# A change to a kernel

A Trainium2 kernel in raw Bass. Each change is traced through the code before it is run; then its result is given, and at the end why.

## The inputs

From the reference program:

~~~python
kernel_name = 'mk_early_fusion_d2_tok_img256_r4_3bea68'
~~~

The reference program's inputs, by name, type and shape:

~~~text
x: float32 [8, 3, 128, 128]
txt: float32 [8, 128, 64]
L0_tok_Wp: float32 [768, 64]
L0_tok_bp: float32 [64]
L0_tok_W1: float32 [2, 64]
L0_tok_b1: float32 [64]
L0_tok_W2: float32 [64, 64]
L0_tok_b2: float32 [64]
L0_attn_W_alpha: float32 [64, 64]
L0_attn_W_beta: float32 [64, 64]
L0_attn_W_unary: float32 [64, 64]
L0_attn_b_unary: float32 [64]
L0_attn_W_r: float32 [64, 64]
L0_ffn_ln1_w: float32 [64]
L0_ffn_ln2_w: float32 [64]
L0_ffn_wq: float32 [64, 64]
L0_ffn_wk: float32 [32, 64]
L0_ffn_wv: float32 [32, 64]
L0_ffn_wo: float32 [64, 64]
L0_ffn_router_w: float32 [8, 64]
L0_ffn_w1: float32 [8, 170, 64]
L0_ffn_w2: float32 [8, 64, 170]
L0_ffn_w3: float32 [8, 170, 64]
L1_attn_Wt: float32 [64, 32]
L1_attn_Wx: float32 [32, 64]
L1_attn_bh: float32 [32]
L1_attn_Wa: float32 [32, 1]
L1_attn_ba: float32 [1]
L1_ffn_Wr: float32 [64, 8]
L1_ffn_br: float32 [8]
L1_ffn_W1: float32 [8, 64, 128]
L1_ffn_b1: float32 [8, 128]
L1_ffn_W2: float32 [8, 128, 64]
L1_ffn_b2: float32 [8, 64]
L1_ffn_gamma: float32 [64]
L1_ffn_beta: float32 [64]
~~~

## The kernel

This version passes the check below. Parts that the changes do not touch are left out, as marked.

~~~python
from contextlib import ExitStack
import numpy as np
import concourse.bass as bass
from concourse import mybir
ALU = mybir.AluOpType
ACT = mybir.ActivationFunctionType
F32 = mybir.dt.float32
BF16 = mybir.dt.bfloat16
X = mybir.AxisListType.X
B = 8
CH, HW, PS = 3, 128, 16
NPS = HW // PS
NPATCH = NPS * NPS
TXT = 128
N = NPATCH + TXT
D = 64
P = N // 2
NT = 2 * B
TOK = B * N
KC = CH * PS * PS // 128
PAIRS = B // 2
CW = 2 * N
NH, NKV, HD = 4, 2, 16
NE, HID = 8, 170
HALL = NE * HID
MT = -(-HALL // 128)
MPAD = MT * 128
U = 32
IB = 128 // U
NCH = P // IB
RND = 8
FE = 128
CAP = float(-(-TOK * 5 // (4 * 8)))
NEG = -1e30
QK = (5, 0)
FILLS = 13
RSQ = {}
_at = 0
for _name, _n in (("z1", PAIRS), ("z2", PAIRS), ("xn", 1), ("xr", 1), ("z3", PAIRS), ("z4", PAIRS), ("y", PAIRS)):
    RSQ[_name] = _at
    _at += _n
W64 = {}
_at = 0
for _name, _n in (("Wa", D), ("Wb", D), ("Wu", D + 1), ("WrT", D), ("ln1", 1), ("ln2", 1),
                  ("q", 128), ("k", 128), ("ks", 128), ("v", NKV * HD),
# ... lines 46 to 52 left out
for _name, _n in (("ident", 128), ("qtab", N), ("cos", N), ("sin", N), ("head", NH), ("rank", NE), ("wo", D),
                  ("w2", MT * D), ("was", RND * U), ("ba", 1), ("bh", 1), ("gamma", D), ("beta", D),
                  ("e2", NE * D)):
# ... lines 56 to 58 left out
def early_fusion(nc, patches, wpatch, txt, w64_d, e1row, tok66, tok3, c128_d, b2_d, idb_d, sel_d, rep_d, mask_d, hot_d, out):
    qrows = nc.dram_tensor("qrows", (2, B, 3, P, U), BF16, kind="Internal").ap()
    with ExitStack() as ctx:
        def sb(name, shape, dt=F32):
            return ctx.enter_context(nc.sbuf_tensor(name, shape, dt))
        S = {n: ctx.enter_context(nc.semaphore(n)) for n in (
            "ld_x", "ld_txt", "ld_w64", "ld_row", "ld_c", "ld_tok", "ld_b", "ld_b2", "ld_hot", "st_q", "ld_q0", "ld_q", "st_out",
            "filled", "gc_ready", "gt_ready", "lnw_ready", "rep_ready",
            "dve", "ctr", "var", "veps", "rstd", "fo",
            "hid_mm", "hid", "emb_mm", "emb", "embT", "h0",
            "gmm",
            "z1", "zT_mm", "zT", "gv_mm", "v_sb", "zv_mm", "zv", "p_mm", "p_sb", "lo_mm", "hz1", "h1",
            "xn", "z2", "xT_mm", "xT", "v_mm", "vall", "qk_mm", "rope_cs", "keys", "headq", "vb", "s_mm", "nmax", "p_exp", "pnorm",
            "pt_mm", "pt_sb", "y_mm", "y_sb", "pr_mm", "x2",
            "xr", "rT_mm", "rT", "lg_mm", "lg_max", "lg_exp", "wp3", "wT_mm", "wT", "up_mm", "silu", "bw", "hh",
            "dn_mm", "ym", "ymT_mm", "h2",
            "z3", "aT_mm", "aT", "q_mm", "k_mm", "qp", "kb", "kp", "bld_mm", "tanh", "al_mm", "al_sb", "amax", "aexp", "pn",
            "pt2_mm", "pt2", "c_mm", "h3",
            "z4", "fT_mm", "fT", "msum", "rl_mm", "rl_max", "rl_exp", "ld_mm", "r2max", "r2exp", "e2exp",
            "wd", "zb", "wdT_mm", "wdT", "b2w_mm", "dg", "wB_mm", "bB_mm", "wbc", "w2s", "e1_mm", "gelu", "e2_mm", "oT",
            "o_mm", "y_out")}
        w64 = sb("w64", [128, NW64])
        c128 = sb("c128", [128, NC128])
        xP = sb("xP", [128, KC, B * NPATCH])
        wpT = sb("wpT", [128, KC, D])
        t66 = sb("t66", [D + 2, D])
# ... lines 85 to 90 left out
        GT = sb("GT", [D, D])
        GC = sb("GC", [128, 2 * D])
        def w(name, lo=0, hi=None):
            at, n = W64[name]
            return w64[:, at + lo:at + (n if hi is None else hi)]
        def c(name):
            at, n = C128[name]
            return c128[:, at:at + n]
        ident = c("ident")
        H = sb("H", [P, NT, D])
        Z = sb("Z", [P, NT, D])
        Y = sb("Y", [P, NT, D])
        XN = sb("XN", [P, NT, D])
        HZ = sb("HZ", [P, NT, D])
        V = XN
        stat = sb("stat", [P, NT, 6])
        mv = sb("mv", [P, NT, 2])
        rstd = sb("rstd", [P, NT])
        mhalf = sb("mhalf", [P, NT])
        r2 = sb("r2", [P, NT])
        dg = sb("dg", [P, NT])
        TA = sb("TA", [128, TOK])
        TB = sb("TB", [128, TOK])
        embS = sb("embS", [D, B * NPATCH])
        ZV = sb("ZV", [D, B * D])
        PB = sb("PB", [128, B, D])
        Vall = sb("Vall", [P, NT, NKV, 2 * HD])
        Vb = sb("Vb", [P, 4, NKV, 2 * HD])
        headq = sb("headq", [128, NH, CW])
        SP_ = sb("SP_", [128, 2, 2, NH, 3 * P])
# ... lines 121 to 124 left out
        PT = SP_[0:P, 1]
        yT = sb("yT", [128, CW])
        ones = sb("ones", [128, 128])
# ... lines 128 to 136 left out
        QA = up_sb[:, :, :, :].rearrange("p a b n -> p (a b n)")[:, 0:TOK]
# ... lines 138 to 142 left out
        RH = sb("RH", [3 * U + 6, B, 2, N], BF16)
        LQ_ = sb("LQ_", [128, B, NCH, 128], BF16)
        LQ = LQ_[0:3 * U + 6]
        TH = SP_[:, :, :, :, :].rearrange("p a b c d -> p (a b c d)")[:, 0:12 * CW].rearrange("p (s j n) -> p s j n", s=4, j=3)
        AL = headq[:, 0, :].rearrange("p (a n) -> p a n", a=2)
# ... lines 148 to 150 left out
        rt = sb("rt", [B, 16, NE])
        rs = sb("rs", [B, 24])
        wdT = sb("wdT", [NE, B])
        b2w = sb("b2w", [B, D])
        dgw = Vall[0:B].rearrange("p t k e -> p (t k e)")[:, 0:B * (NE + D)]
        wBC = sb("wBC", [128, B, NE])
        bBC = HZ[:, 8:16, :]
        W2S = SP_[:, :, :, :, :].rearrange("p a b c d -> p (a b c d)")[:, 0:B * NE * D].rearrange(
            "p (b e d) -> p b e d", b=B, e=NE)
        G1 = LQ_[:, :, :, :].rearrange("p b c q -> p (b c q)").bitcast(F32).rearrange(
            "p (g e n) -> p g e n", g=PAIRS, e=NE)
        oT = headq[:, 2, :].rearrange("p (s n) -> p s n", s=2)
        ps = ctx.enter_context(nc.psum_tensor("ps", [128, 8, 512], F32))
        def bank(i, rows, *dims):
            n = 1
            for x in dims:
                n *= x
            v = ps[0:rows, i, 0:n]
            if len(dims) == 2:
                v = v.rearrange("p (a b) -> p a b", a=dims[0])
            if len(dims) == 3:
                v = v.rearrange("p (a b c) -> p a b c", a=dims[0], b=dims[1])
            return v
        def mm(out_, lhsT, rhs, start=True, stop=True, **k):
            return nc.tensor.matmul(out_, lhsT, rhs, start=start, stop=stop, **k)
        def bc(ap, n):
            return ap.unsqueeze(2).to_broadcast([ap.shape[0], ap.shape[1], n])
        def after(eng, name, n):
            if not isinstance(n, int) or n > 0:
                eng.wait_ge(S[name], n)
        block = ctx.enter_context(nc.Block())
        @block.sync
        def _(sp):
            for k in range(KC):
                sp.dma_start(xP[:, k, :], patches[:, k, :]).then_inc(S["ld_x"], 16)
            sp.dma_start(c128[:, :], c128_d).then_inc(S["ld_c"], 16)
            sp.wait_ge(S["qp"], 1)
            for half in range(2):
                sp.dma_start(qrows[half].rearrange("b a p u -> p (b a) u"),
                             qp[:, half, :, :, :].rearrange("p b a u -> p (b a) u")).then_inc(S["st_q"], 16)
            sp.wait_ge(S["st_q"], 32)
            for b in range(B):
                for half in range(2):
                    row = 3 * U + 3 * half
                    sp.dma_start(LQ[row:row + 3, b, :, :].rearrange("o c q -> o (c q)"),
                                 qrows[half, b].rearrange("a p u -> a (p u)")).then_inc(S["ld_q" if b else "ld_q0"], 16)
            for g in range(PAIRS):
                sp.wait_ge(S["y_out"], g + 1)
                for i in range(2):
                    sp.dma_start(out[2 * g:2 * g + 2, i * P:(i + 1) * P, :].rearrange("b p d -> p b d"),
                                 Y[:, 4 * g + i:4 * g + 4:2, :]).then_inc(S["st_out"], 16)
            sp.wait_ge(S["st_out"], 32 * PAIRS)
        @block.gpsimd
        def _(pool):
            pool.dma_start(idb[:, :], idb_d).then_inc(S["ld_b"], 16)
            pool.dma_start(rep[:, :], rep_d).then_inc(S["ld_b"], 16)
            pool.dma_start(sel[:, :], sel_d).then_inc(S["ld_b"], 16)
            pool.dma_start(mask[:, :], mask_d).then_inc(S["ld_b"], 16)
            pool.dma_start(RH[3 * U:3 * U + 6, :, :, :], hot_d).then_inc(S["ld_hot"], 16)
            fills = [(w64[D:128, :], 0.0), (GC[D:128, :], 0.0), (PB[D:128, :, :], 0.0), (TB[D:128, :], 0.0),
                     (ms[D:128, :], 0.0), (TA[D:128, :], 0.0),
                     (TA[D:D + 1, :], 1.0), (TB[D:D + 1, :], 1.0), (ms[D:D + 1, :], 1.0), (hid[D:D + 2, :], 1.0),
                     (ones[:, :], 1.0), (mhalf[:, :], -0.5), (Vall[:, :, :, :], 0.0)]
            for n, (ap, value) in enumerate(fills):
                if n:
                    pool.wait_ge(S["filled"], n)
                nc.gpsimd.memset(ap, value).then_inc(S["filled"], 1)
            pool.wait_ge(S["filled"], FILLS)
            pool.dma_start(w64[D:D + 1, W64["e1"][0]:NW64], e1row).then_inc(S["ld_row"], 16)
            def rsqrt(n, out_, in_, eps):
                pool.wait_ge(S["var"], n)
                nc.gpsimd.tensor_scalar(out_, in_, eps, None, ALU.add).then_inc(S["veps"], 1)
                pool.wait_ge(S["veps"], n)
                half = mhalf[:, 0:out_.shape[1]]
                nc.gpsimd.tensor_tensor(out_, out_, half, ALU.pow).then_inc(S["rstd"], 1)
            def layer_rstd(name, c):
                rsqrt(RSQ[name] + c + 1, rstd[:, 4 * c:4 * c + 4], mv[:, 4 * c:4 * c + 4, 1], 1e-5)
            for g in range(PAIRS):
                layer_rstd("z1", g)
            pool.wait_ge(S["z1"], PAIRS)
            nc.gpsimd.tensor_tensor(HZ[:, :, :], H[:, :, :], Z[:, :, :], ALU.add).then_inc(S["hz1"], 1)
            for g in range(PAIRS):
                layer_rstd("z2", g)
            rsqrt(RSQ["xn"] + 1, r2[:, :], r2[:, :], 1e-6)
            for g in range(PAIRS):
                pool.wait_ge(S["rope_cs"], g + 1)
                nc.gpsimd.tensor_tensor(TB[:, g * CW:(g + 1) * CW], kcs[:, 0, :], kcs[:, 1, :], ALU.add
                                        ).then_inc(S["keys"], 1)
            def head_queries(g):
                after(pool, "s_mm", g * 2)
                nc.gpsimd.tensor_tensor(headq[:, :, :], QA[:, bass.ds(g * CW, CW)].unsqueeze(1).to_broadcast([128, NH, CW]),
                                        bc(c("head"), CW), ALU.mult).then_inc(S["headq"], 1)
            pool.wait_ge(S["keys"], PAIRS)
            head_queries(0)
            with pool.Fori(1, PAIRS) as g:
                head_queries(g)
            rsqrt(RSQ["xr"] + 1, r2[:, :], r2[:, :], 1e-6)
            for name in ("z3", "z4", "y"):
                for g in range(PAIRS):
                    layer_rstd(name, g)
        @block.scalar
        def _(act):
            act.dma_start(wpT[:, :, :], wpatch).then_inc(S["ld_tok"], 16)
            act.dma_start(t66[:, :], tok66).then_inc(S["ld_tok"], 16)
            act.dma_start(t3[:, :], tok3).then_inc(S["ld_tok"], 16)
            act.dma_start(w64[0:D, :], w64_d).then_inc(S["ld_w64"], 16)
            act.dma_start(H[NPATCH:P, 0:NT:2, :], txt[:, 0:P - NPATCH, :].rearrange("b p d -> p b d")
# ... lines 258 to 270 left out
            def feature_major(dst, done, ready):
                for g in range(PAIRS):
                    act.wait_ge(done, g + 1)
                    nc.scalar.copy(dst[0:D, g * CW:(g + 1) * CW], bank(g, D, CW)).then_inc(ready, 1)
# ... lines 275 to 313 left out
            def silus(g):
                for m in range(MT):
                    rows = min(128, HALL - 128 * m)
                    act.wait_ge(S["up_mm"], g * MT + (m + 1))
                    after(act, "bw", g * MT + max(m - 1, 0))
                    nc.scalar.activation(silu[0:rows, m % 2, :], ps[0:rows, 3 * (m % 2), 0:CW],
                                         ACT.Silu).then_inc(S["silu"], 1)
                    if m == 1 and not isinstance(g, int):
                        out_ready(g - 1)
            def out_ready(g):
                act.wait_ge(S["dn_mm"], g * MT + MT)
                nc.scalar.copy(ym[:, :], bank(6, 128, N)).then_inc(S["ym"], 1)
# ... lines 326 to 334 left out
            def softmax_exp(b):
                act.wait_ge(S["amax"], b + 1)
                nc.scalar.activation(AL[:, 0, :], AL[:, 0, :], ACT.Exp, bias=ast[:, 0, 1:2], accum_out=ast[:, 0, 2:3])
                nc.scalar.activation(AL[0:64, 1, :], AL[0:64, 1, :], ACT.Exp, bias=ast[0:64, 1, 1:2],
                                     accum_out=ast[0:64, 1, 2:3]).then_inc(S["aexp"], 1)
            def tanhs(b):
                for r in range(RND):
                    act.wait_ge(S["bld_mm"], b * RND + (r + 1))
                    after(act, "al_mm", b * RND + (r - 3))
                    nc.scalar.activation(TH[:, r % 4, :, :], ps[:, 3 * (r % 2):3 * (r % 2) + 3, 0:CW],
                                         ACT.Tanh).then_inc(S["tanh"], 1)
                    if r == 3 and b > 0:
                        softmax_exp(b - 1)
            tanhs(0)
            for b in range(1, B):
                tanhs(b)
            softmax_exp(B - 1)
            feature_major(TA, S["fT_mm"], S["fT"])
            def gelus(g):
                for e in range(NE):
                    act.wait_ge(S["e1_mm"], g * NE + (e + 1))
                    nc.scalar.activation(G1[:, g, e, :], ps[:, e % 4, 0:CW], ACT.Gelu).then_inc(S["gelu"], 1)
            act.wait_ge(S["rl_max"], 1)
            nc.scalar.activation(rt[:, 1, :], rt[:, 0, :], ACT.Exp, accum_out=rs[:, 1:2]).then_inc(S["rl_exp"], 1)
            gelus(0)
            act.wait_ge(S["r2max"], 1)
            nc.scalar.activation(rt[:, 4, :], rt[:, 3, :], ACT.Exp, accum_out=rs[:, 3:4]).then_inc(S["r2exp"], 1)
            gelus(1)
            act.wait_ge(S["e2exp"], 1)
            nc.scalar.activation(rs[:, 11:12], rs[:, 10:11], ACT.Exp).then_inc(S["e2exp"], 1)
            gelus(2)
            act.wait_ge(S["wdT_mm"], 1)
            nc.scalar.copy(wdT[:, :], bank(5, NE, B)).then_inc(S["wdT"], 1)
            act.wait_ge(S["b2w_mm"], 1)
            nc.scalar.copy(b2w[:, :], bank(6, B, D)).then_inc(S["wdT"], 1)
            gelus(3)
            act.wait_ge(S["bB_mm"], 1)
            nc.scalar.copy(bBC[:, :, :], bank(7, P, B, D)).then_inc(S["wbc"], 1)
            for g in range(PAIRS):
                act.wait_ge(S["e2_mm"], g + 1)
                after(act, "o_mm", g - 1)
                nc.scalar.copy(oT[:, g % 2, :], bank(4 + g % 2, 128, N)).then_inc(S["oT"], 1)
        @block.vector
        def _(dve):
            count = [0]
            def link(ins, base=0):
                count[0] += 1
                ins.then_inc(S["dve"], 1)
                dve.wait_ge(S["dve"], base + count[0])
            V_ = nc.vector
            def stats(src, name, g):
                for t in range(4 * g, 4 * g + 4):
                    last = V_.bn_stats(stat[:, t, :], src[:, t, :])
                link(last)
                for t in range(4 * g, 4 * g + 4):
                    last = V_.bn_aggr(mv[:, t, :], stat[:, t, :])
                last.then_inc(S["var"], 1)
            def centre(src, dst, name, g):
                dve.wait_ge(S["var"], RSQ[name] + g + 1)
                t = slice(4 * g, 4 * g + 4)
                V_.tensor_tensor(dst[:, t, :], src[:, t, :], bc(mv[:, t, 0], D), ALU.subtract).then_inc(S["ctr"], 1)
            def scaled(dst, name, g):
                dve.wait_ge(S["rstd"], RSQ[name] + g + 1)
                dve.wait_ge(S["ctr"], CTR[name] + g + 1)
                t = slice(4 * g, 4 * g + 4)
                return V_.tensor_tensor(dst[:, t, :], dst[:, t, :], bc(rstd[:, t], D), ALU.mult)
            CTR = {name: k * PAIRS for k, name in enumerate(("z1", "z2", "z3", "z4", "y"))}
            def norm(src, dst, name, done, chunks=range(PAIRS)):
                ready = []
                for g in chunks:
                    stats(src, name, g)
                    centre(src, dst, name, g)
                    if ready:
                        scaled(dst, name, ready[-1]).then_inc(S[done], 1)
                    ready.append(g)
                scaled(dst, name, ready[-1]).then_inc(S[done], 1)
# ... lines 411 to 420 left out
            dve.wait_ge(S["h0"], 1)
            dve.wait_ge(S["ld_txt"], 32)
            norm(H, Z, "z1", "z1")
            dve.wait_ge(S["z1"], PAIRS)
            for q in range(PAIRS):
                dve.wait_ge(S["v_sb"], q + 1)
# ... lines 427 to 434 left out
                                        ALU.subtract)
            link(last)
            dve.wait_ge(S["hz1"], 1)
            V_.scalar_tensor_tensor(H[:, :, :], Y[:, :, :], 1.0 / N, HZ[:, :, :], ALU.mult, ALU.add).then_inc(S["h1"], 1)
            dve.wait_ge(S["h1"], 1)
            norm(H, Z, "z2", "z2")
            dve.wait_ge(S["z2"], PAIRS)
            link(V_.tensor_tensor(r2[:, :], rstd[:, :], rstd[:, :], ALU.mult))
            V_.tensor_tensor(r2[:, :], r2[:, :], mv[:, :, 1], ALU.mult).then_inc(S["var"], 1)
            dve.wait_ge(S["rstd"], RSQ["xn"] + 1)
            V_.tensor_tensor(XN[:, :, :], Z[:, :, :], bc(r2[:, :], D), ALU.mult).then_inc(S["xn"], 1)
            for g in range(PAIRS):
                dve.wait_ge(S["qk_mm"], g + 1)
                after(dve, "keys", g)
                for j, (dst, tab) in enumerate(((QA[:, g * CW:(g + 1) * CW], "qtab"), (kcs[:, 0, :], "cos"),
                                                (kcs[:, 1, :], "sin"))):
                    last = V_.tensor_tensor(dst.rearrange("p (i n) -> p i n", i=2),
                                            ps[:, QK[g % 2] + j, 0:CW].rearrange("p (i n) -> p i n", i=2),
                                            c(tab).unsqueeze(1).to_broadcast([128, 2, N]), ALU.mult)
                last.then_inc(S["rope_cs"], 1)
            def maxima(g, i, base=0):
                dve.wait_ge(S["s_mm"], g * 2 + (i + 1))
                V_.tensor_reduce(nmx[:, i, 0, :], ps[0:P, 4 * i:4 * i + 4, 0:P], axis=X, op=ALU.max)
                link(V_.tensor_reduce(nmx[:, i, 1, :], ps[0:P, 4 * i:4 * i + 4, P:3 * P], axis=X, op=ALU.max), base)
                V_.tensor_scalar(nmx[:, i, :, :], nmx[:, i, :, :], -(HD ** -0.5), None, ALU.mult).then_inc(S["nmax"], 1)
            def divide(g, i, base=0):
                dve.wait_ge(S["p_exp"], g * 2 + (i + 1))
                link(V_.reciprocal(asum[:, i, :, :], asum[:, i, :, :]), base)
                V_.tensor_tensor(Pex[:, i, :, 0:P], Pex[:, i, :, 0:P], bc(asum[:, i, 0, :], P), ALU.mult)
                V_.tensor_tensor(Pex[:, i, :, P:3 * P], Pex[:, i, :, P:3 * P], bc(asum[:, i, 1, :], N),
                                 ALU.mult).then_inc(S["pnorm"], 1)
            def residual(g, i):
                dve.wait_ge(S["pr_mm"], g * 2 + (i + 1))
                V_.tensor_tensor(Y[:, bass.ds(g * 4 + 2 * i, 2), :], bank(4 * i + 2, P, 2, D),
                                 Z[:, bass.ds(g * 4 + 2 * i, 2), :], ALU.add).then_inc(S["x2"], 1)
# ... lines 470 to 472 left out
            CHB = 4
            def attend(g):
                count[0] = b0
                base = g * CHB
                divide(g, 0, base)
                divide(g, 1, base)
                for i in range(2):
                    residual(g, i)
                    maxima(g + 1, i, base)
                assert count[0] - b0 == CHB
# ... lines 483 to 493 left out
            V_.tensor_scalar(r2[:, :], r2[:, :], 1.0 / D, None, ALU.mult).then_inc(S["var"], 1)
            dve.wait_ge(S["rstd"], RSQ["xr"] + 1)
            V_.tensor_tensor(XN[:, :, :], Y[:, :, :], bc(r2[:, :], D), ALU.mult).then_inc(S["xr"], 1)
# ... lines 497 to 505 left out
            def first_max(src, dst, s):
                link(V_.tensor_reduce(s, src, axis=X, op=ALU.max))
                link(V_.tensor_tensor(dst, src, bc(s, NE), ALU.is_equal))
                link(V_.tensor_tensor(dst, dst, rank, ALU.mult))
                link(V_.tensor_reduce(s, dst, axis=X, op=ALU.max))
                link(V_.tensor_tensor(dst, dst, bc(s, NE), ALU.is_equal))
# ... lines 512 to 520 left out
            def split3(src, hi, mid, lo, rest):
                link(V_.tensor_copy(hi, src))
                link(V_.tensor_tensor(rest, src, hi, ALU.subtract))
                link(V_.tensor_copy(mid, rest))
                return V_.tensor_tensor(lo, rest, mid, ALU.subtract)
            split3(pr[:, :, :], wp3[:, :, 0, :], wp3[:, :, 1, :], wp3[:, :, 2, :], lg[:, :, :]).then_inc(S["wp3"], 1)
            def add_mixture(g):
                dve.wait_ge(S["ymT_mm"], g + 1)
                V_.tensor_tensor(H[:, bass.ds(g * 4, 4), :].rearrange("p (i h) d -> p i h d", i=2),
                                 H[:, bass.ds(g * 4, 4), :].rearrange("p (i h) d -> p i h d", i=2),
                                 bank(7, P, 2, 2, D).rearrange("p h i d -> p i h d"), ALU.add).then_inc(S["h2"], 1)
# ... lines 532 to 563 left out
                def seen(ap):
                    return ap[:, cols].rearrange("p (b n) -> p b n", b=2)
# ... lines 566 to 620 left out
            V_.tensor_scalar(rt[:, 2, :], rt[:, 1, :], rs[:, 1:2], None, ALU.mult).then_inc(S["wd"], 1)
# ... lines 622 to 631 left out
            def first_max8(src, dst, s):
                link(V_.tensor_reduce(s, src, axis=X, op=ALU.max))
                link(V_.tensor_scalar(dst, src, s, None, ALU.is_equal))
                link(V_.tensor_tensor(dst, dst, c("rank")[0:B], ALU.mult))
                link(V_.tensor_reduce(rs[:, 4:5], dst, axis=X, op=ALU.max))
                link(V_.tensor_scalar(dst, dst, rs[:, 4:5], None, ALU.is_equal))
# ... lines 638 to 643 left out
            link(V_.scalar_tensor_tensor(rt[:, 11, :], rt[:, 10, :], rs[:, 11:12], rt[:, 8, :], ALU.mult, ALU.add))
            link(V_.reciprocal(rs[:, 12:13], rs[:, 12:13]))
            V_.tensor_scalar(rt[:, 12, :], rt[:, 11, :], rs[:, 12:13], None, ALU.mult).then_inc(S["wd"], 1)
            dve.wait_ge(S["wd"], 2)
            eye = ident[0:B, 0:B]
            V_.tensor_tensor(dgw[:, 0:B * NE].rearrange("p (b e) -> p b e", b=B),
                             rt[:, 12, :].unsqueeze(1).to_broadcast([B, B, NE]), bc(eye, NE), ALU.mult)
            dve.wait_ge(S["wdT"], 2)
            V_.tensor_tensor(dgw[:, B * NE:].rearrange("p (b e) -> p b e", b=B),
                             b2w[:, :].unsqueeze(1).to_broadcast([B, B, D]), bc(eye, D), ALU.mult).then_inc(S["dg"], 1)
            dve.wait_ge(S["wB_mm"], 1)
            V_.tensor_copy(wBC[:, :, :], bank(6, 128, B, NE)).then_inc(S["wbc"], 1)
            dve.wait_ge(S["wbc"], 2)
            for i in range(B):
                V_.tensor_tensor(W2S[:, i, :, :], c("e2").rearrange("p (e d) -> p e d", e=NE),
                                 bc(wBC[:, i, :], D), ALU.mult).then_inc(S["w2s"], 1)
                if i == 1:
                    V_.tensor_tensor(Z[:, :, :].rearrange("p (b h) d -> p b h d", h=2),
                                     Z[:, :, :].rearrange("p (b h) d -> p b h d", h=2),
                                     bBC.unsqueeze(2).to_broadcast([P, B, 2, D]), ALU.add)
                    V_.tensor_tensor(H[:, :, :], H[:, :, :], c("beta")[0:P].unsqueeze(1).to_broadcast([P, NT, D]),
                                     ALU.add).then_inc(S["zb"], 1)
            dve.wait_ge(S["zb"], 1)
            def last_norm(g):
                t = slice(4 * g, 4 * g + 4)
                link(scaled(Y, "y", g))
                link(V_.tensor_tensor(Y[:, t, :], Y[:, t, :], c("gamma")[0:P].unsqueeze(1).to_broadcast([P, 4, D]),
                                      ALU.mult))
                V_.tensor_tensor(Y[:, t, :], Y[:, t, :], H[:, t, :], ALU.add).then_inc(S["y_out"], 1)
            for g in range(PAIRS):
                dve.wait_ge(S["o_mm"], g + 1)
                V_.tensor_tensor(Y[:, 4 * g:4 * g + 4, :].rearrange("p (i h) d -> p i h d", i=2),
                                 Z[:, 4 * g:4 * g + 4, :].rearrange("p (i h) d -> p i h d", i=2),
                                 bank(6 + g % 2, P, 2, 2, D).rearrange("p h i d -> p i h d"), ALU.add).then_inc(S["fo"], 1)
                dve.wait_ge(S["fo"], g + 1)
                stats(Y, "y", g)
                centre(Y, Y, "y", g)
                if g:
                    last_norm(g - 1)
            last_norm(PAIRS - 1)
        @block.tensor
        def _(pe):
            pe.wait_ge(S["ld_tok"], 48)
            mm(bank(0, D, NPATCH), t3[:, 0:D], t3[:, D:]).then_inc(S["hid_mm"], 1)
            pe.wait_ge(S["ld_w64"], 16)
            mm(bank(1, D, D), w("Wa")[0:D], w("Wb")[0:D])
            mm(bank(2, D + 1, D), w("Wu")[0:D], w("WrT")[0:D])
            mm(bank(3, D, D), w("Wb")[0:D], w("Wa")[0:D]).then_inc(S["gmm"], 1)
            for k in range(KC):
                pe.wait_ge(S["ld_x"], 16 * KC) if k == 0 else None
                mm(bank(4, D, B * NPATCH), wpT[:, k, :], xP[:, k, :], start=(k == 0), stop=False)
            pe.wait_ge(S["hid"], 1)
            pe.wait_ge(S["filled"], FILLS)
            mm(bank(4, D, B, NPATCH), t66[:, :], hid[:, :].unsqueeze(1).to_broadcast([D + 2, B, NPATCH]),
               start=False, stop=True).then_inc(S["emb_mm"], 1)
            pe.wait_ge(S["emb"], 1)
            pe.wait_ge(S["ld_c"], 16)
            for b in range(B):
                last = nc.tensor.transpose(bank(5, NPATCH, B, D)[:, b, :], embS[:, b * NPATCH:(b + 1) * NPATCH],
                                           ident[0:D, 0:D])
            last.then_inc(S["embT"], 1)
            def transposes(src, ready, done, each=True):
                for g in range(PAIRS):
                    pe.wait_ge(ready, g + 1 if each else 1)
                    for t in range(4):
                        last = nc.tensor.transpose(bank(g, D, 4, P)[:, t, :], src[:, 4 * g + t, :], ident[0:P, 0:P])
                    last.then_inc(done, 1)
# ... lines 711 to 728 left out
            for q in range(2):
                for t in range(8):
                    a = (8 * q + t) * P
                    last = mm(bank(2 + q, P, 8, D)[:, t, :], TA[:, a:a + P], PB[:, (8 * q + t) // 2, :])
                last.then_inc(S["lo_mm"], 1)
            pe.wait_ge(S["lnw_ready"], 1)
            transposes(XN, S["xn"], S["xT_mm"], each=False)
            pe.wait_ge(S["xT"], PAIRS)
            pe.wait_ge(S["ld_b"], 64)
            for g in range(PAIRS):
                for t in range(4 * g, 4 * g + 4):
                    last = mm(bank(4, P, NT, NKV * HD)[:, t, :], TB[:, t * P:(t + 1) * P], w("v"))
                if g == PAIRS - 1:
                    last.then_inc(S["v_mm"], 1)
                after(pe, "rope_cs", g - 1)
                for j, name in enumerate(("q", "k", "ks")):
                    last = mm(ps[:, QK[g % 2] + j, 0:CW], w(name), TB[:, g * CW:(g + 1) * CW])
                last.then_inc(S["qk_mm"], 1)
            def scores(g, i):
                if i == 0:
                    pe.wait_ge(S["headq"], g + 1)
                after(pe, "x2", g * 2 + (i - 1))
                for h in range(NH):
                    for t in range(2):
                        a = i * N + t * P
                        mm(ps[0:P, 4 * i + h, t * P:t * P + (t + 1) * P], headq[:, h, a:a + P],
                           TB[:, bass.ds(g * CW + i * N, (t + 1) * P)], stop=False, skip_group_check=True)
                        last = mm(ps[0:P, 4 * i + h, 2 * t * P:(2 * t + 1) * P], idb[0:P, 0:P], mask[:, :],
                                  start=False, skip_group_check=True)
                last.then_inc(S["s_mm"], 1)
            def probs_to_keys(g, i):
                pe.wait_ge(S["pnorm"], g * 2 + (i + 1))
                for h in range(NH):
                    for at in (0, P, 2 * P):
                        last = nc.tensor.transpose(ps[0:P, 4 * i + h, at:at + P], Pex[:, i, h, at:at + P],
                                                   ident[0:P, 0:P])
                last.then_inc(S["pt_mm"], 1)
# ... lines 766 to 784 left out
            def attend(g):
                probs_to_keys(g, 0)
                weigh(g, 0)
                probs_to_keys(g, 1)
                scores(g + 1, 0)
                weigh(g, 1)
                scores(g + 1, 1)
# ... lines 792 to 809 left out
            def up(g, m):
                rows = min(128, HALL - 128 * m)
                bk = 3 * (m % 2)
                before = g * MT + max(m - 1, 0)
                rhs = TA[:, bass.ds(g * CW, CW)]
                after(pe, "silu", before)
                mm(ps[0:rows, bk, 0:CW], w("w1", 128 * m, 128 * m + rows), rhs)
                after(pe, "bw", before)
                mm(ps[0:rows, bk + 1, 0:CW], w("w3", 128 * m, 128 * m + rows), rhs)
            def spread_weights(g, m):
                rows = min(128, HALL - 128 * m)
                mm(ps[0:rows, 3 * (m % 2) + 2, 0:CW], sel[:, 128 * m:128 * m + rows],
                   wT[:, bass.ds(g * CW, CW)]).then_inc(S["up_mm"], 1)
            def down(g, m):
                rows = min(128, HALL - 128 * m)
                pe.wait_ge(S["hh"], g * MT + (m + 1))
                if m == 0:
                    after(pe, "ym", g)
                w2 = c("w2").rearrange("p (m d) -> p m d", m=MT)[0:rows, m, :]
                for i in range(2):
                    last = mm(ps[64 * i:64 * i + 64, 6, 0:N], w2, hh[0:rows, m % 2, i * N:(i + 1) * N],
                              start=(m == 0), stop=(m == MT - 1), skip_group_check=True)
                last.then_inc(S["dn_mm"], 1)
            def to_tokens(g):
                pe.wait_ge(S["ym"], g + 1)
                for t in range(2):
                    last = nc.tensor.transpose(bank(7, P, 2, 2 * D)[:, t, :], ym[:, t * P:(t + 1) * P], ident)
                last.then_inc(S["ymT_mm"], 1)
# ... lines 838 to 869 left out
            def build(b, r):
                after(pe, "tanh", b * RND + (r - 1))
                for j in range(3):
                    last = mm(ps[:, 3 * (r % 2) + j, 0:CW],
                              LQ[:, bass.ds(b, 1), RND * j + r, :].rearrange("p o q -> p (o q)"),
                              RH[:, bass.ds(b, 1), :, :].rearrange("p o s n -> p (o s n)"))
                last.then_inc(S["bld_mm"], 1)
            def contract(b, r):
                pe.wait_ge(S["tanh"], b * RND + (r + 1))
                if r == 0:
                    after(pe, "al_sb", b)
                for j in range(3):
                    for s in range(2):
                        n = j + 3 * s
                        last = mm(ps[32 * (n % 4):32 * (n % 4) + 32, 6, N * (n // 4):N * (n // 4) + N], was[:, r, :],
                                  TH[:, r % 4, j, s * N:(s + 1) * N], start=(r == 0 and n < 4), stop=(r == RND - 1),
                                  skip_group_check=True)
                last.then_inc(S["al_mm"], 1)
            def keys_first(b):
                pe.wait_ge(S["pn"], b + 1)
                for t in range(2):
                    nc.tensor.transpose(bank(7, P, 2, N)[:, t, 0:128], AL[:, 0, t * P:(t + 1) * P], ident)
                    last = nc.tensor.transpose(bank(7, P, 2, N)[:, t, 128:N], AL[0:64, 1, t * P:(t + 1) * P],
                                               ident[0:64, 0:64])
                last.then_inc(S["pt2_mm"], 1)
            def values(b):
                pe.wait_ge(S["pt2"], b + 1)
                for q in range(2):
                    for t in range(2):
                        last = mm(bank(7, P, 2, D)[:, q, :], PT2[:, t, q * P:(q + 1) * P],
                                  Z[:, bass.ds(b * 2 + t, 1), :].rearrange("p o d -> p (o d)"),
                                  start=(t == 0), stop=(t == 1))
                last.then_inc(S["c_mm"], 1)
            def image(b):
# ... lines 904 to 908 left out
                if b == 1:
                    pe.wait_ge(S["ld_q"], 32 * (B - 1))
                for r in range(RND):
                    build(b, r)
# ... lines 913 to 922 left out
                image(b)
            contract(B - 1, RND - 2)
            contract(B - 1, RND - 1)
            keys_first(B - 1)
            values(B - 1)
            transposes(Z, S["z4"], S["fT_mm"])
            def hidden(g):
                for e in range(NE):
                    after(pe, "gelu", g * NE + (e - 3))
                    mm(ps[:, e % 4, 0:CW], w("e1", e * FE, (e + 1) * FE), TA[:, g * CW:(g + 1) * CW]
                       ).then_inc(S["e1_mm"], 1)
            pe.wait_ge(S["ld_row"], 16)
            pe.wait_ge(S["msum"], 1)
            mm(bank(4, B, NE), ms[:, :], w("wr")).then_inc(S["rl_mm"], 1)
            hidden(0)
            pe.wait_ge(S["wd"], 1)
            mm(bank(5, B, NE), ones[0:B, 0:B], rt[:, 2, :]).then_inc(S["ld_mm"], 1)
            hidden(1)
            hidden(2)
            pe.wait_ge(S["wd"], 2)
            nc.tensor.transpose(bank(5, NE, B), rt[:, 12, :], ident[0:B, 0:B]).then_inc(S["wdT_mm"], 1)
            pe.wait_ge(S["wdT"], 1)
            pe.wait_ge(S["ld_b2"], 16)
            mm(bank(6, B, D), wdT[:, :], b2s[:, :]).then_inc(S["b2w_mm"], 1)
            hidden(3)
            pe.wait_ge(S["dg"], 1)
            mm(bank(6, 128, B * NE), ones[0:B, :], dgw[:, 0:B * NE]).then_inc(S["wB_mm"], 1)
            mm(bank(7, P, B * D), ones[0:B, 0:P], dgw[:, B * NE:]).then_inc(S["bB_mm"], 1)
            pe.wait_ge(S["wbc"], 2)
            def mix(g):
                after(pe, "oT", g - 1)
                for i in range(2):
                    pe.wait_ge(S["w2s"], g * 2 + i + 1)
                    for e in range(NE):
                        last = mm(ps[64 * i:64 * i + 64, 4 + g % 2, 0:N], W2S[:, 2 * g + i, e, :],
                                  G1[:, g, e, i * N:(i + 1) * N],
                                  start=(e == 0), stop=(e == NE - 1), skip_group_check=True)
                last.then_inc(S["e2_mm"], 1)
            def mixed_to_tokens(g):
                pe.wait_ge(S["oT"], g + 1)
                after(pe, "fo", g - 1)
                for t in range(2):
                    last = nc.tensor.transpose(bank(6 + g % 2, P, 2, 2 * D)[:, t, :], oT[:, g % 2, t * P:(t + 1) * P],
                                               ident)
                last.then_inc(S["o_mm"], 1)
            pe.wait_ge(S["gelu"], PAIRS * NE)
            for g in range(PAIRS):
                mix(g)
# ... lines 971 to 973 left out
_ARGS = ("patches", "wpatch", "txt", "w64", "e1row", "tok66", "tok3", "c128", "b2", "idb", "sel", "rep", "mask", "hot")
def _layout(x, txt, L0_tok_Wp, L0_tok_bp, L0_tok_W1, L0_tok_b1, L0_tok_W2, L0_tok_b2, L0_attn_W_alpha,
# ... lines 976 to 981 left out
    def zeros(*s):
        return np.zeros(s, f)
# ... lines 984 to 987 left out
    def heads(wt, per, halves):
        o = zeros(D, 128)
        for h in range(NH):
            rows = wt[(h // per) * HD:(h // per + 1) * HD]
            for n, swap in enumerate(halves):
                at = 32 * h + n * HD
                o[:, at:at + HD] = (np.concatenate([rows[HD // 2:], rows[:HD // 2]]) if swap else rows).T
        return o
# ... lines 996 to 1011 left out
    cos = np.tile(np.cos(ang), (half, 1))
    sin = np.tile(np.sin(ang) * np.where(np.arange(HD) < HD // 2, -1, 1)[:, None], (half, 1))
# ... lines 1014 to 1043 left out
def kernel(**inputs):
# ... lines 1045 to 1049 left out
    for name in _ARGS:
        arrays[f"in_{name}_dram"] = d[name]
        args.append(nc.dram_tensor(f"in_{name}_dram", d[name].shape, mybir.dt.from_np(d[name].dtype),
                                   kind="ExternalInput").ap())
    args.append(nc.dram_tensor("out_dram", (B, N, D), F32, kind="ExternalOutput").ap())
# ... lines 1055 to 1058 left out
~~~

## The check

Each version is built for the chip and then run in the instruction-level simulator with its race detector on. The run must end, and the outputs must be finite and agree with the reference within bounds. A version can fail by a data race, a semaphore race, a deadlock, NaN or inf, wrong values, a read of memory that it has not written, or a refusal by the build. The simulator fills memory that was never written with NaN and refuses most reads of bytes that still belong to an earlier tile.

## Change 1, to the kernel above

~~~diff
--- before.py
+++ after.py
@@ -36,7 +36,7 @@
 FILLS = 13
 RSQ = {}
 _at = 0
-for _name, _n in (("z1", PAIRS), ("z2", PAIRS), ("xn", 1), ("xr", 1), ("z3", PAIRS), ("z4", PAIRS), ("y", PAIRS)):
+for _name, _n in (("z1", PAIRS), ("z2", PAIRS), ("xn", PAIRS), ("xr", 1), ("z3", PAIRS), ("z4", PAIRS), ("y", PAIRS)):
     RSQ[_name] = _at
     _at += _n
 W64 = {}
@@ -62,20 +62,20 @@
         def sb(name, shape, dt=F32):
             return ctx.enter_context(nc.sbuf_tensor(name, shape, dt))
         S = {n: ctx.enter_context(nc.semaphore(n)) for n in (
-            "ld_x", "ld_txt", "ld_w64", "ld_row", "ld_c", "ld_tok", "ld_b", "ld_b2", "ld_hot", "st_q", "ld_q0", "ld_q", "st_out",
+            "ld_x0", "ld_x1", "ld_txt", "ld_w64", "ld_row", "ld_c", "ld_tok", "ld_b", "ld_b2", "ld_hot", "st_q", "ld_q0", "ld_q", "st_out",
             "filled", "gc_ready", "gt_ready", "lnw_ready", "rep_ready",
             "dve", "ctr", "var", "veps", "rstd", "fo",
             "hid_mm", "hid", "emb_mm", "emb", "embT", "h0",
             "gmm",
             "z1", "zT_mm", "zT", "gv_mm", "v_sb", "zv_mm", "zv", "p_mm", "p_sb", "lo_mm", "hz1", "h1",
-            "xn", "z2", "xT_mm", "xT", "v_mm", "vall", "qk_mm", "rope_cs", "keys", "headq", "vb", "s_mm", "nmax", "p_exp", "pnorm",
+            "xn", "rr", "z2", "xT_mm", "xT", "v_mm", "vall", "qk_mm", "rope_cs", "keys", "headq", "vb", "s_mm", "nmax", "p_exp", "pnorm",
             "pt_mm", "pt_sb", "y_mm", "y_sb", "pr_mm", "x2",
             "xr", "rT_mm", "rT", "lg_mm", "lg_max", "lg_exp", "wp3", "wT_mm", "wT", "up_mm", "silu", "bw", "hh",
             "dn_mm", "ym", "ymT_mm", "h2",
             "z3", "aT_mm", "aT", "q_mm", "k_mm", "qp", "kb", "kp", "bld_mm", "tanh", "al_mm", "al_sb", "amax", "aexp", "pn",
             "pt2_mm", "pt2", "c_mm", "h3",
             "z4", "fT_mm", "fT", "msum", "rl_mm", "rl_max", "rl_exp", "ld_mm", "r2max", "r2exp", "e2exp",
-            "wd", "zb", "wdT_mm", "wdT", "b2w_mm", "dg", "wB_mm", "bB_mm", "wbc", "w2s", "e1_mm", "gelu", "e2_mm", "oT",
+            "wd", "zb", "hb", "wdT_mm", "wdT", "b2w_mm", "dg", "wB_mm", "bB_mm", "wbc", "w2s", "e1_mm", "gelu", "e2_mm", "oT",
             "o_mm", "y_out")}
         w64 = sb("w64", [128, NW64])
         c128 = sb("c128", [128, NC128])
@@ -182,7 +182,7 @@
         @block.sync
         def _(sp):
             for k in range(KC):
-                sp.dma_start(xP[:, k, :], patches[:, k, :]).then_inc(S["ld_x"], 16)
+                sp.dma_start(xP[:, k, :], patches[:, k, :]).then_inc(S["ld_x0" if k < KC // 2 else "ld_x1"], 16)
             sp.dma_start(c128[:, :], c128_d).then_inc(S["ld_c"], 16)
             sp.wait_ge(S["qp"], 1)
             for half in range(2):
@@ -231,7 +231,8 @@
             nc.gpsimd.tensor_tensor(HZ[:, :, :], H[:, :, :], Z[:, :, :], ALU.add).then_inc(S["hz1"], 1)
             for g in range(PAIRS):
                 layer_rstd("z2", g)
-            rsqrt(RSQ["xn"] + 1, r2[:, :], r2[:, :], 1e-6)
+            for g in range(PAIRS):
+                rsqrt(RSQ["xn"] + g + 1, r2[:, 4 * g:4 * g + 4], r2[:, 4 * g:4 * g + 4], 1e-6)
             for g in range(PAIRS):
                 pool.wait_ge(S["rope_cs"], g + 1)
                 nc.gpsimd.tensor_tensor(TB[:, g * CW:(g + 1) * CW], kcs[:, 0, :], kcs[:, 1, :], ALU.add
@@ -350,8 +351,8 @@
                 tanhs(b)
             softmax_exp(B - 1)
             feature_major(TA, S["fT_mm"], S["fT"])
-            def gelus(g):
-                for e in range(NE):
+            def gelus(g, experts=range(NE)):
+                for e in experts:
                     act.wait_ge(S["e1_mm"], g * NE + (e + 1))
                     nc.scalar.activation(G1[:, g, e, :], ps[:, e % 4, 0:CW], ACT.Gelu).then_inc(S["gelu"], 1)
             act.wait_ge(S["rl_max"], 1)
@@ -362,14 +363,16 @@
             gelus(1)
             act.wait_ge(S["e2exp"], 1)
             nc.scalar.activation(rs[:, 11:12], rs[:, 10:11], ACT.Exp).then_inc(S["e2exp"], 1)
-            gelus(2)
+            gelus(2, range(6))
             act.wait_ge(S["wdT_mm"], 1)
             nc.scalar.copy(wdT[:, :], bank(5, NE, B)).then_inc(S["wdT"], 1)
+            gelus(2, range(6, NE))
             act.wait_ge(S["b2w_mm"], 1)
             nc.scalar.copy(b2w[:, :], bank(6, B, D)).then_inc(S["wdT"], 1)
-            gelus(3)
+            gelus(3, range(3))
             act.wait_ge(S["bB_mm"], 1)
-            nc.scalar.copy(bBC[:, :, :], bank(7, P, B, D)).then_inc(S["wbc"], 1)
+            nc.scalar.copy(bBC[:, :, :], bank(6, P, B, D)).then_inc(S["wbc"], 1)
+            gelus(3, range(3, NE))
             for g in range(PAIRS):
                 act.wait_ge(S["e2_mm"], g + 1)
                 after(act, "o_mm", g - 1)
@@ -438,11 +441,18 @@
             V_.scalar_tensor_tensor(H[:, :, :], Y[:, :, :], 1.0 / N, HZ[:, :, :], ALU.mult, ALU.add).then_inc(S["h1"], 1)
             dve.wait_ge(S["h1"], 1)
             norm(H, Z, "z2", "z2")
-            dve.wait_ge(S["z2"], PAIRS)
-            link(V_.tensor_tensor(r2[:, :], rstd[:, :], rstd[:, :], ALU.mult))
-            V_.tensor_tensor(r2[:, :], r2[:, :], mv[:, :, 1], ALU.mult).then_inc(S["var"], 1)
-            dve.wait_ge(S["rstd"], RSQ["xn"] + 1)
-            V_.tensor_tensor(XN[:, :, :], Z[:, :, :], bc(r2[:, :], D), ALU.mult).then_inc(S["xn"], 1)
+            for g in range(PAIRS):
+                t = slice(4 * g, 4 * g + 4)
+                dve.wait_ge(S["z2"], g + 1)
+                V_.tensor_tensor(r2[:, t], rstd[:, t], rstd[:, t], ALU.mult).then_inc(S["rr"], 1)
+            for g in range(PAIRS):
+                t = slice(4 * g, 4 * g + 4)
+                dve.wait_ge(S["rr"], g + 1)
+                V_.tensor_tensor(r2[:, t], r2[:, t], mv[:, t, 1], ALU.mult).then_inc(S["var"], 1)
+            for g in range(PAIRS):
+                t = slice(4 * g, 4 * g + 4)
+                dve.wait_ge(S["rstd"], RSQ["xn"] + g + 1)
+                V_.tensor_tensor(XN[:, t, :], Z[:, t, :], bc(r2[:, t], D), ALU.mult).then_inc(S["xn"], 1)
             for g in range(PAIRS):
                 dve.wait_ge(S["qk_mm"], g + 1)
                 after(dve, "keys", g)
@@ -647,40 +657,61 @@
             dve.wait_ge(S["wd"], 2)
             eye = ident[0:B, 0:B]
             V_.tensor_tensor(dgw[:, 0:B * NE].rearrange("p (b e) -> p b e", b=B),
-                             rt[:, 12, :].unsqueeze(1).to_broadcast([B, B, NE]), bc(eye, NE), ALU.mult)
+                             rt[:, 12, :].unsqueeze(1).to_broadcast([B, B, NE]), bc(eye, NE), ALU.mult).then_inc(S["dg"], 1)
+            V_.tensor_tensor(H[:, :, :], H[:, :, :], c("beta")[0:P].unsqueeze(1).to_broadcast([P, NT, D]),
+                             ALU.add).then_inc(S["hb"], 1)
+            dve.wait_ge(S["wB_mm"], 1)
+            link(V_.tensor_copy(wBC[:, :, :], bank(7, 128, B, NE)))
+            def scale_weights(b):
+                V_.tensor_tensor(W2S[:, b, :, :], c("e2").rearrange("p (e d) -> p e d", e=NE),
+                                 bc(wBC[:, b, :], D), ALU.mult).then_inc(S["w2s"], 1)
+            scale_weights(0)
+            scale_weights(1)
             dve.wait_ge(S["wdT"], 2)
             V_.tensor_tensor(dgw[:, B * NE:].rearrange("p (b e) -> p b e", b=B),
                              b2w[:, :].unsqueeze(1).to_broadcast([B, B, D]), bc(eye, D), ALU.mult).then_inc(S["dg"], 1)
-            dve.wait_ge(S["wB_mm"], 1)
-            V_.tensor_copy(wBC[:, :, :], bank(6, 128, B, NE)).then_inc(S["wbc"], 1)
-            dve.wait_ge(S["wbc"], 2)
-            for i in range(B):
-                V_.tensor_tensor(W2S[:, i, :, :], c("e2").rearrange("p (e d) -> p e d", e=NE),
-                                 bc(wBC[:, i, :], D), ALU.mult).then_inc(S["w2s"], 1)
-                if i == 1:
-                    V_.tensor_tensor(Z[:, :, :].rearrange("p (b h) d -> p b h d", h=2),
-                                     Z[:, :, :].rearrange("p (b h) d -> p b h d", h=2),
-                                     bBC.unsqueeze(2).to_broadcast([P, B, 2, D]), ALU.add)
-                    V_.tensor_tensor(H[:, :, :], H[:, :, :], c("beta")[0:P].unsqueeze(1).to_broadcast([P, NT, D]),
-                                     ALU.add).then_inc(S["zb"], 1)
+            for b in range(2, B):
+                scale_weights(b)
+            dve.wait_ge(S["wbc"], 1)
+            V_.tensor_tensor(Z[:, :, :].rearrange("p (b h) d -> p b h d", h=2),
+                             Z[:, :, :].rearrange("p (b h) d -> p b h d", h=2),
+                             bBC.unsqueeze(2).to_broadcast([P, B, 2, D]), ALU.add).then_inc(S["zb"], 1)
             dve.wait_ge(S["zb"], 1)
-            def last_norm(g):
-                t = slice(4 * g, 4 * g + 4)
-                link(scaled(Y, "y", g))
-                link(V_.tensor_tensor(Y[:, t, :], Y[:, t, :], c("gamma")[0:P].unsqueeze(1).to_broadcast([P, 4, D]),
-                                      ALU.mult))
-                V_.tensor_tensor(Y[:, t, :], Y[:, t, :], H[:, t, :], ALU.add).then_inc(S["y_out"], 1)
-            for g in range(PAIRS):
+            dve.wait_ge(S["hb"], 1)
+            def with_residual(g):
                 dve.wait_ge(S["o_mm"], g + 1)
                 V_.tensor_tensor(Y[:, 4 * g:4 * g + 4, :].rearrange("p (i h) d -> p i h d", i=2),
                                  Z[:, 4 * g:4 * g + 4, :].rearrange("p (i h) d -> p i h d", i=2),
                                  bank(6 + g % 2, P, 2, 2, D).rearrange("p h i d -> p i h d"), ALU.add).then_inc(S["fo"], 1)
-                dve.wait_ge(S["fo"], g + 1)
-                stats(Y, "y", g)
-                centre(Y, Y, "y", g)
+            def marked(ins):
+                count[0] += 1
+                ins.then_inc(S["dve"], 1)
+                return count[0]
+            for g in range(PAIRS + 1):
+                old = slice(4 * g - 4, 4 * g)
+                if g < PAIRS:
+                    with_residual(g)
                 if g:
-                    last_norm(g - 1)
-            last_norm(PAIRS - 1)
+                    n_scaled = marked(scaled(Y, "y", g - 1))
+                if g < PAIRS:
+                    dve.wait_ge(S["fo"], g + 1)
+                    for t in range(4 * g, 4 * g + 4):
+                        last = V_.bn_stats(stat[:, t, :], Y[:, t, :])
+                    n_stats = marked(last)
+                if g:
+                    dve.wait_ge(S["dve"], n_scaled)
+                    n_gamma = marked(V_.tensor_tensor(Y[:, old, :], Y[:, old, :],
+                                                      c("gamma")[0:P].unsqueeze(1).to_broadcast([P, 4, D]), ALU.mult))
+                if g < PAIRS:
+                    dve.wait_ge(S["dve"], n_stats)
+                    for t in range(4 * g, 4 * g + 4):
+                        last = V_.bn_aggr(mv[:, t, :], stat[:, t, :])
+                    last.then_inc(S["var"], 1)
+                if g:
+                    dve.wait_ge(S["dve"], n_gamma)
+                    V_.tensor_tensor(Y[:, old, :], Y[:, old, :], H[:, old, :], ALU.add).then_inc(S["y_out"], 1)
+                if g < PAIRS:
+                    centre(Y, Y, "y", g)
         @block.tensor
         def _(pe):
             pe.wait_ge(S["ld_tok"], 48)
@@ -690,7 +721,10 @@
             mm(bank(2, D + 1, D), w("Wu")[0:D], w("WrT")[0:D])
             mm(bank(3, D, D), w("Wb")[0:D], w("Wa")[0:D]).then_inc(S["gmm"], 1)
             for k in range(KC):
-                pe.wait_ge(S["ld_x"], 16 * KC) if k == 0 else None
+                if k == 0:
+                    pe.wait_ge(S["ld_x0"], 16 * (KC // 2))
+                if k == KC // 2:
+                    pe.wait_ge(S["ld_x1"], 16 * (KC - KC // 2))
                 mm(bank(4, D, B * NPATCH), wpT[:, k, :], xP[:, k, :], start=(k == 0), stop=False)
             pe.wait_ge(S["hid"], 1)
             pe.wait_ge(S["filled"], FILLS)
@@ -732,7 +766,7 @@
                     last = mm(bank(2 + q, P, 8, D)[:, t, :], TA[:, a:a + P], PB[:, (8 * q + t) // 2, :])
                 last.then_inc(S["lo_mm"], 1)
             pe.wait_ge(S["lnw_ready"], 1)
-            transposes(XN, S["xn"], S["xT_mm"], each=False)
+            transposes(XN, S["xn"], S["xT_mm"])
             pe.wait_ge(S["xT"], PAIRS)
             pe.wait_ge(S["ld_b"], 64)
             for g in range(PAIRS):
@@ -926,8 +960,8 @@
             keys_first(B - 1)
             values(B - 1)
             transposes(Z, S["z4"], S["fT_mm"])
-            def hidden(g):
-                for e in range(NE):
+            def hidden(g, experts=range(NE)):
+                for e in experts:
                     after(pe, "gelu", g * NE + (e - 3))
                     mm(ps[:, e % 4, 0:CW], w("e1", e * FE, (e + 1) * FE), TA[:, g * CW:(g + 1) * CW]
                        ).then_inc(S["e1_mm"], 1)
@@ -938,17 +972,20 @@
             pe.wait_ge(S["wd"], 1)
             mm(bank(5, B, NE), ones[0:B, 0:B], rt[:, 2, :]).then_inc(S["ld_mm"], 1)
             hidden(1)
-            hidden(2)
+            hidden(2, range(6))
             pe.wait_ge(S["wd"], 2)
             nc.tensor.transpose(bank(5, NE, B), rt[:, 12, :], ident[0:B, 0:B]).then_inc(S["wdT_mm"], 1)
+            hidden(2, range(6, NE))
+            pe.wait_ge(S["dg"], 1)
+            mm(bank(7, 128, B * NE), ones[0:B, :], dgw[:, 0:B * NE]).then_inc(S["wB_mm"], 1)
             pe.wait_ge(S["wdT"], 1)
             pe.wait_ge(S["ld_b2"], 16)
             mm(bank(6, B, D), wdT[:, :], b2s[:, :]).then_inc(S["b2w_mm"], 1)
-            hidden(3)
-            pe.wait_ge(S["dg"], 1)
-            mm(bank(6, 128, B * NE), ones[0:B, :], dgw[:, 0:B * NE]).then_inc(S["wB_mm"], 1)
-            mm(bank(7, P, B * D), ones[0:B, 0:P], dgw[:, B * NE:]).then_inc(S["bB_mm"], 1)
-            pe.wait_ge(S["wbc"], 2)
+            hidden(3, range(3))
+            pe.wait_ge(S["dg"], 2)
+            mm(bank(6, P, B * D), ones[0:B, 0:P], dgw[:, B * NE:]).then_inc(S["bB_mm"], 1)
+            hidden(3, range(3, NE))
+            pe.wait_ge(S["wbc"], 1)
             def mix(g):
                 after(pe, "oT", g - 1)
                 for i in range(2):
~~~

### Trace

1. The diff, in order.
- `RSQ["xn"]` grows from 1 entry to PAIRS=4.
- Semaphore `ld_x` becomes `ld_x0`/`ld_x1`; `rr` and `hb` are new.
- The sync DMAs of `xP` signal one of two semaphores.
- GpSimd runs four `xn` rsqrts on `r2` chunks.
- ScalarE: `gelus` takes ranges, and `bBC` is copied from bank 6.
- VectorE: `xn` is chunked through `r2` and `XN`.
- VectorE: `dgw`, `H`, `wBC`, `W2S` and `Z` are reordered, and the last norm is interleaved.
- TensorE: split `ld_x` waits, per-chunk `XN` transposes, split `hidden`, wB to bank 7, bB to bank 6, and `wbc` waited at 1.

2. RSQ numbers. The bases are z1=0, z2=4, xn=8, xr=12, z3=13, z4=17, y=21. VectorE raises `var` to 8 in z2, to 9..12 in the new second loop, and to 13 at xr. GpSimd calls rsqrt with n=9, 10, 11, 12, then `RSQ["xr"] + 1`=13. Each call raises `veps` and `rstd` once, so `pool.wait_ge(S["veps"], n)` matches. `CTR` is a separate table that does not contain xn. The counts agree.

3. Data of the xn chunks. For g=0, `dve.wait_ge(S["z2"], 1)`, then `r2[:,0:4]` = rstd², raising `rr` to 1. The second loop waits `rr` 1 and multiplies by `mv[:,0:4,1]`, whose bn_aggr was covered by centre's `var` wait. GpSimd then changes `r2[:,0:4]` in place while VectorE may be writing `r2[:,4:8]`: disjoint columns. `XN` chunk g waits `rstd` 8+g+1, so g=3 waits 12. Could `var` 9 be met by another chunk's increment? All come from VectorE, whose queue the Trainium skill's PSUM page calls strict FIFO, and chunk 0 is first. `Z` chunk g was scaled before `z2` g+1. All reads are covered.

4. `XN` is also `V`. Is an earlier reader of V still live? The first XN write follows `h1`, z2 and rstd 9, no earlier in the chain than the old write, which followed rstd 9 as well. The printed chain reaches it through the H update that uses the low-rank result, and lo_mm sits behind V's products in TensorE order. Part of that text is left out, but the relation to it is not moved.

5. `transposes(XN, S["xn"], S["xT_mm"])` with each=True waits xn g+1, then reads `XN[:, 4g..4g+3]` and writes bank g. That is exactly the chunk VectorE signalled. Banks 2 and 3 held lo_mm results that VectorE consumed before `h1`. ScalarE copies bank g after xT_mm g+1 into `TB` chunk g; the next matmuls wait `xT` 4. Nothing waits for the old single increment in the printed lines.

6. `ld_x`. KC=6, so k=0..2 signal ld_x0 to 48 and k=3..5 signal ld_x1 to 48. TensorE waits 16*3=48 at k=0 and 48 at k=3. Both are full totals, so partial increments of several DMAs cannot satisfy them early. The accumulation group in bank 4 is merely paused. Semaphores number about 130 against the 256 on the core, of which some are reserved.

7. Tail schedule, checked for a cycle.
- TensorE `hidden(2, range(6))`, wd 2, transpose to bank 5, then e=6, 7 needing gelu 19 and 20. ScalarE has done 22 before waiting wdT_mm.
- TensorE waits `dg` 1, which VectorE gives straight after wd 2, then wB into bank 7.
- wdT 1 comes from ScalarE; then b2w goes into bank 6.
- ScalarE does gelus 23 and 24, copies b2w (wdT 2), and gelus 25..27.
- TensorE `hidden(3, range(3))` needs 21..23, then dg 2, which VectorE gives after wdT 2.
- bB goes to bank 6; `hidden(3, 3..7)` needs 24..28. Gelu 28 is ScalarE's first after bB_mm and needs e1_mm 28, which is e=3 and is issued. No cycle appears.

8. Banks 6 and 7. Does bB overwrite b2w while ScalarE reads it? bB waits `dg` 2, whose increment follows `dve.wait_ge(S["wdT"], 2)`, raised by the copy itself. Bank 6 is next written by mixed_to_tokens(0), behind `pe.wait_ge(S["wbc"], 1)`, raised by the bBC copy. Bank 7 is read by VectorE into `wBC`; its next writer, mixed_to_tokens(1), follows mix waits on `w2s`, which come after `link` of that copy. Bank 7's earlier result was consumed by VectorE before dg 1. B*D=512 floats fill exactly one bank. Bank 5 is free by wdT 1 before mix(1).

9. `dgw`: TensorE reads columns 0:64 while VectorE later writes 64:576, disjoint, and Vall gives 1024 per row. `wBC` is linked before `scale_weights(0)`. `W2S` needs 4096 of SP_'s 4608 floats; its old contents, TH, were last read by contract, which precedes c_mm and thus everything up to wd 2. Writing W2S before bB is therefore still after that reader.

10. `H` plus beta now runs right after dg 1. Could another engine still read H? The printed cross-engine readers are GpSimd's HZ sum, finished at hz1. `y_out` adds use H after hb 1. `Z` plus bBC waits wbc 1, and TensorE's Z transposes precede the gelus ScalarE ran before wbc. `with_residual` reads Z after zb 1. These orders hold.

11. The final loop, g=0: Y chunk 0, fo 1, bn_stats, n_stats, bn_aggr raising var to 22, centre (ctr 17). g=1: residual chunk 1, `scaled(Y,"y",0)` waits rstd 22 and ctr 17, marked; fo 2, stats marked; wait n_scaled, gamma; wait n_stats, bn_aggr var 23; wait n_gamma, add H, y_out 1; centre(1). g=2 repeats with var 24. g=4 runs only scaled(3), gamma and add, giving y_out 4. Does `marked` use absolute values? The preceding links use base 0 with the same `count[0]`, so it does. A wait for n_scaled after n_stats has also been queued is safe because one in-order engine raises both.

12. Can the loop stall on o_mm? with_residual(1) precedes scaled(0) but needs only o_mm 2. mixed_to_tokens(1) applies no fo wait, (2) needs fo 1 and (3) needs fo 2, all raised before VectorE's corresponding wait. rstd needs only var. The sync DMAs read Y after its last write. The omitted lines 971 to 973 hold mixed_to_tokens calls and are not touched by the change.

13. Weighing. No fault was found in the counts, aliases or banks. The riskiest new access is the bB matmul into bank 6 just after b2w; `pe.wait_ge(S["dg"], 2)` behind VectorE's wdT 2 closes it. The forecast is that the version passes.

Verdict before the run: it passes the check (chance of passing: 90 in 100).

### Result

The version passed the check.

## Why change 1 passed

A near version deadlocked:

~~~text
DeadlockException: Deadlock detected!
simulate(): machine quiescent with 26 timeline(s) still parked — deadlock:
  core 0 I-1819: parked on SemWait { wait: SyncWait { sync_type: semaphore, id: 228, ant_name: Some("o_mm"), wait_mode: sem_ge_imm, wait_value: Some(1), wait_reg: None }, receive_overhead_ns: 7 }
  core 0 I-240: parked on SemWait { wait: SyncWait { sync_type: semaphore, id: 121, ant_name: Some("var"), wait_mode: sem_ge_imm, wait_value: Some(22), wait_reg: None }, receive_overhead_ns: 35 }
[cut]
~~~

From that version to this one:

~~~diff
--- before.py
+++ after.py
@@ -986,5 +986,5 @@
             mm(bank(6, P, B * D), ones[0:B, 0:P], dgw[:, B * NE:]).then_inc(S["bB_mm"], 1)
             hidden(3, range(3, NE))
-            pe.wait_ge(S["wbc"], 2)
+            pe.wait_ge(S["wbc"], 1)
             def mix(g):
                 after(pe, "oT", g - 1)
~~~

The place most easily broken is the target of `wbc`. Formerly two instructions raised it: ScalarE's `bBC` copy and VectorE's `wBC` copy, hence the waits for 2. Now the `wBC` copy is wrapped in `link(...)`, which raises `dve`; only `nc.scalar.copy(bBC[:, :, :], bank(6, P, B, D)).then_inc(S["wbc"], 1)` still raises `wbc`, so its maximum is 1. `pe.wait_ge(S["wbc"], 1)` matches that.

The near version kept 2 there. TensorE could then never reach `mix(0)` or the transposes that raise `o_mm`. Its message shows a wait for `o_mm` at 1, likely VectorE in `with_residual(0)`, and one for `var` at 22, which is `RSQ["y"] + 1`, likely GpSimd in the first `y` rsqrt. Both are downstream; the TensorE wait itself is in the cut part or unprinted.

The data stay covered at 1. The `wBC` read of bank 7 is followed by `link` before any `w2s`, and `mix` waits on `w2s` before `mixed_to_tokens(1)` rewrites that bank. The `bBC` read of bank 6 is covered by `wbc` itself. The rule, that a wait must not exceed the increments its semaphore can get, comes from the code; the message shows the effect.

On a chip. No chip run of this version is shown, and a pass in the simulator leaves that open.

The trace in hindsight. The forecast was right. Step 8 supplied the deciding fact: `wbc` at 1 is "raised by the bBC copy", with the bank 7 read covered through `link` and `w2s`. Step 7's walk for a cycle stopped at `hidden(3, ...)`, before the `wbc` wait, and no step counted that the second increment had gone; step 13 named the bank 6 overwrite as riskiest instead. Step 4's V readers and step 12's `mixed_to_tokens` calls rest on left-out lines. So does step 11's absolute `dve` count, since the count is reset in `attend` and what follows is partly omitted; the clean run settles that doubt in the simulator.

To carry over. When a change moves one of a semaphore's increments to another semaphore, recount all remaining increments and compare them with every wait on it, on each engine. Then check that the read once covered by the lost increment is still ordered by another wait.
